# A change to a kernel

A Trainium2 kernel in raw Bass. Each change is traced through the code before it is run; then its result is given, and at the end why.

## The inputs

From the reference program:

~~~python
kernel_name = 'mk_early_fusion_d1_tok_img1024_r4_8daf4b'
~~~

The reference program's inputs, by name, type and shape:

~~~text
x: float32 [32, 3, 96, 96]
txt: float32 [32, 32, 256]
L0_tok_ln1_g: float32 [768]
L0_tok_ln1_b: float32 [768]
L0_tok_W_proj: float32 [768, 256]
L0_tok_b_proj: float32 [256]
L0_tok_ln2_g: float32 [256]
L0_tok_ln2_b: float32 [256]
L0_tok_cls_token: float32 [1, 1, 256]
L0_tok_pos_emb: float32 [1, 37, 256]
L0_attn_q_w: float32 [16, 64, 256]
L0_attn_q_b: float32 [16, 1, 64]
L0_attn_k_w: float32 [16, 64, 256]
L0_attn_k_b: float32 [16, 1, 64]
L0_attn_v_w: float32 [16, 64, 256]
L0_attn_v_b: float32 [16, 1, 64]
L0_attn_l_w: float32 [256, 1024]
L0_attn_l_b: float32 [1, 256]
L0_ffn_w_g: float32 [256, 8]
L0_ffn_c_fc: float32 [8, 256, 1024]
L0_ffn_c_proj: float32 [8, 1024, 256]
~~~

## The kernel

This version passes the check below. Parts that the changes do not touch are left out, as marked.

~~~python
from contextlib import ExitStack
import concourse.bass as bass
from concourse import mybir
F32 = mybir.dt.float32
F32R = mybir.dt.float32r
BF16 = mybir.dt.bfloat16
I32 = mybir.dt.int32
U32 = mybir.dt.uint32
ALU = mybir.AluOpType
ACT = mybir.ActivationFunctionType
AX = mybir.AxisListType.X
BATCH, SEQ, D = 32, 69, 256
NPATCH, NTXT, PD = 36, 32, 768
HEADS, HD = 16, 64
NEXP, FF, TOPK = 8, 1024, 2
TOKENS = BATCH * SEQ
CAP = TOPK * 5 * TOKENS // (4 * NEXP)
CAP += CAP % 2
EPS = 1e-5
SCALE = HD ** -0.5
KD = D // 128
# ... lines 22 to 29 stand in the diff
GROUPS = BATCH // BPG
GT = BPG * SEQ
TPG = 3
TR = GT // TPG
TILES = GROUPS * TPG
NQKV = 3 * PAIRS
UNITS = 2 * BPG
UH = HEADS // 2
UP = UH // 2
ROW = D + 1 + NEXP
NSLOT = NEXP * CAP
XR = CAP // 6
XT = CAP // XR
# ... lines 43 to 59 stand in the diff
    def of(self, f):
        if self.k is None:
            return f(self.i)
        return self.k * (f(self.i + self.span) - f(self.i)) + f(self.i)
def sweep(eng, body, n, head, tail, span):
    for i in range(head):
        body(Step(i))
    with eng.Fori(0, (n - head - tail) // span) as k:
        for i in range(head, head + span):
            body(Step(i, k, span))
    for i in range(n - tail, n):
        body(Step(i))
def wait(eng, sem, step, f):
    assert step.k is None or f(step.i) >= 0
    if step.k is not None or f(step.i) > 0:
        eng.wait_ge(sem, step.of(f))
def wait_apart(eng, sem, step, f):
    wait(eng, sem, step, f)
    if step.k is not None:
        eng.nop(nofuse=True)
def bank_uses():
    order = [("xt", 0, c) for c in range(KD)] + [("qkv", 0, c) for c in range(NQKV)]
    for g in range(GROUPS + 1):
# ... lines 83 to 85 left out
def qkv_of(u):
    first = (0, 0, 5, 8, 12, 15, 19, 22, NQKV)
    return range(first[u], first[u + 1])
def group_uses(g, u):
# ... lines 90 to 95 left out
    if g + 1 < GROUPS:
        if u == 0:
            uses += [("xt", g + 1, c) for c in range(KD)]
        uses += [("qkv", g + 1, c) for c in qkv_of(u)]
    return uses
# ... lines 101 to 107 stand in the diff
        def sb(name, shape, dt=F32, stack=ctx):
            return stack.enter_context(nc.sbuf_tensor(name, shape, dt))
        def sem(name):
            return ctx.enter_context(nc.semaphore(name))
        pair = [ctx.enter_context(nc.psum_tensor(f"pair{i}", [128, 2, 512], F32)) for i in range(2)]
        shared = [ctx.enter_context(nc.psum_tensor(f"shared{i}", [128, 512], F32)) for i in range(2)]
        vt_ps = ctx.enter_context(nc.psum_tensor("vt_ps", [128, 512], F32))
        ct_ps = ctx.enter_context(nc.psum_tensor("ct_ps", [128, 512], F32))
        ident = sb("ident", [128, 128])
        rows = sb("rows", [TR, TILES, ROW])
        xg = [sb(f"xg{i}", [XR, XT, ROW]) for i in range(2)]
        pos_sb = sb("pos_sb", [TR, TPG, D])
# ... lines 120 to 122 left out
        half = sb("half", [128, TPG])
# ... lines 124 to 127 left out
        bmem = ctx.enter_context(ExitStack())
        wq_hi = sb("wq_hi", [128, KD, NQKV * 128], F32R, bmem)
        wq_lo = sb("wq_lo", [128, KD, NQKV * 128], F32R, bmem)
        wl_hi = sb("wl_hi", [128, PAIRS, D], F32R, bmem)
        wl_lo = sb("wl_lo", [128, PAIRS, D], F32R, bmem)
        qkv = [sb(f"qkv{i}", [128, NQKV, GT], F32, bmem) for i in range(2)]
        ctx_hi = sb("ctx_hi", [128, PAIRS, GT], F32R, bmem)
        ctx_lo = sb("ctx_lo", [128, PAIRS, GT], F32R, bmem)
# ... lines 136 to 157 stand in the diff
        wl_raw = flat0[:, 0:PAIRS * D].rearrange("p (k n) -> p k n", k=PAIRS)
        at = PAIRS * D
        wp_raw = flat0[:, at:at + KP * D].rearrange("p (k n) -> p k n", k=KP)
        at += KP * D
        patch = [flat0[:, at + i * PD:at + (i + 1) * PD] for i in range(2)]
        at += 2 * PD
# ... lines 164 to 166 left out
        with ExitStack() as smem:
            xT_hi = sb("xT_hi", [128, KD, GT], F32R, smem)
            xT_lo = sb("xT_lo", [128, KD, GT], F32R, smem)
            expo = [sb(f"expo{i}", [SEQ, UH, SEQ], F32, smem) for i in range(2)]
            vals = [sb(f"vals{i}", [SEQ, UH, HD], F32, smem) for i in range(2)]
            top = sb("top", [SEQ, UH], F32, smem)
            zsum = sb("zsum", [SEQ, UH], F32, smem)
            zinv = sb("zinv", [SEQ, UH], F32, smem)
            yT = sb("yT", [128, KD, GT], F32, smem)
            x2T = sb("x2T", [128, KD, GT], F32, smem)
            xn = sb("xn", [TR, TPG, D], F32, smem)
            h2 = sb("h2", [TR, TPG, D], F32, smem)
            n_stat = sb("n_stat", [TR, TPG, 6], F32, smem)
            n_mv = sb("n_mv", [TR, TPG, 2], F32, smem)
            n_rs = sb("n_rs", [TR, TPG], F32, smem)
            m_stat = sb("m_stat", [TR, TPG, 6], F32, smem)
            m_mv = sb("m_mv", [TR, TPG, 2], F32, smem)
            m_rs = sb("m_rs", [TR, TPG], F32, smem)
        bmem.close()
        with ExitStack() as cmem:
# ... lines 187 to 190 left out
            first = sb("first", [TR, TOPK, TILES], F32, cmem)
# ... lines 192 to 214 left out
            yrow = [sb(f"yrow{i}", [XR, XT, D], F32, cmem) for i in range(2)]
        s_const, s_wp, s_small, s_wll = (sem(n) for n in ("s_const", "s_wp", "s_small", "s_wll"))
        s_wql = [sem(f"s_wql{i}") for i in range(2)]
        s_patch = [sem(f"s_patch{i}") for i in range(2)]
        s_pos, s_ident, s_wq_lo2, s_x2c = (sem(n) for n in ("s_pos", "s_ident", "s_wq_lo2", "s_x2c"))
        s_chosen = sem("s_chosen")
# ... lines 221 to 227 stand in the diff
        s_z_ln, s_zmul = sem("s_z_ln"), sem("s_zmul")
        s_wq_hi, s_wq_lo, s_wl_hi, s_wl_lo = (sem(n) for n in ("s_wq_hi", "s_wq_lo", "s_wl_hi", "s_wl_lo"))
        s_full = [sem(f"s_full{i}") for i in range(2)]
        s_free = [sem(f"s_free{i}") for i in range(2)]
        s_h, s_n_ln, s_xn, s_xT_hi, s_xT_lo, s_qkv = (sem(n) for n in ("s_h", "s_n_ln", "s_xn", "s_xT_hi", "s_xT_lo", "s_qkv"))
        s_vt, s_score, s_top, s_sub, s_exp, s_zs, s_zi, s_val, s_ctx, s_c_hi, s_c_lo = (
            sem(n) for n in ("s_vt", "s_score", "s_top", "s_sub", "s_exp", "s_zs", "s_zi", "s_val", "s_ctx", "s_c_hi", "s_c_lo"))
        s_yT, s_h2, s_m_ln, s_x2, s_x2T, s_logit, s_h2_out = (
            sem(n) for n in ("s_yT", "s_h2", "s_m_ln", "s_x2", "s_x2T", "s_logit", "s_h2_out"))
        s_pool, s_masks, s_route, s_gap, s_egap, s_rank_ps, s_fill, s_sent = (
            sem(n) for n in ("s_pool", "s_masks", "s_route", "s_gap", "s_egap", "s_rank_ps", "s_fill", "s_sent"))
        s_fcl, s_pjl, s_fc_hi, s_fc_lo, s_pj_hi, s_pj_lo = (
            sem(n) for n in ("s_fcl", "s_pjl", "s_fc_hi", "s_fc_lo", "s_pj_hi", "s_pj_lo"))
        s_xg = [sem(f"s_xg{i}") for i in range(2)]
        s_xe, s_xe_hi, s_xe_lo, s_mid, s_gelu, s_act_hi, s_act_lo, s_y, s_yrow, s_added = (
            sem(n) for n in ("s_xe", "s_xe_hi", "s_xe_lo", "s_mid", "s_gelu", "s_act_hi", "s_act_lo", "s_y", "s_yrow", "s_added"))
        def use(kind, step, shift, c):
            bank = USE[(kind, step.i + shift, c)][0]
            return bank, lambda i: USE[(kind, i + shift, c)][1]
        def f32(ap):
            return ap.bitcast(F32)
        def piece(st):
            c = st.of(lambda i: (i - 2) * PIECE)
            return slice(c, c + PIECE) if st.k is None else bass.ds(c, PIECE)
        block = ctx.enter_context(nc.Block())
        @block.sync
        def _(sp):
            sp.dma_start(wp_raw, w_proj.rearrange("(k p) n -> p k n", p=128)).then_inc(s_wp, 16)
            sp.dma_start(patch[0], patches[0]).then_inc(s_patch[0], 16)
# ... lines 257 to 259 left out
            sp.dma_start(g2_sb[:, :], ln2_g.broadcast_to([128, D])).then_inc(s_small, 16)
            sp.dma_start(b2_sb[:, :], ln2_b.broadcast_to([128, D])).then_inc(s_small, 16)
            sp.dma_start(zb_sb[:, :], b_proj.broadcast_to([128, D])).then_inc(s_small, 16)
            sp.dma_start(patch[1], patches[1]).then_inc(s_patch[1], 16)
# ... lines 264 to 310 stand in the diff
                sp.dma_start(out_tile[:, bass.ds(g * TPG, TPG), :], h2[:, :, :]).then_inc(s_h2_out, 16)
            def load_fc(e):
                sp.dma_start(raw_fc[:, :, :], c_fc[e].rearrange("o (k p) n -> p (o k) n", p=128)).then_inc(s_fcl, 16)
            def load_pj(e):
                sp.dma_start(raw_pj[:, :, :], c_proj[e].rearrange("o (k p) n -> p (o k) n", p=128)).then_inc(s_pjl, 16)
            def load_slots(e, p):
                sp.dma_start(xg[p][:, :, :],
                             slots_dram[bass.ds(e * CAP, CAP), :].rearrange("(t p) n -> p t n", p=XR))\
                  .then_inc(s_xg[p], 16)
            bank, n = USE[("logit", GROUPS - 1, 0)]
            sp.wait_ge(s_full[bank], n)
            sp.wait_ge(s_c_lo, UNITS * GROUPS)
            sp.wait_ge(s_free[0], USE[("logit", GROUPS - 1, 0)][1] - 1)
            load_fc(slice(0, 1))
            load_pj(slice(0, 1))
            sp.wait_ge(s_sent, 16 * TOPK * TILES)
            load_slots(0, 0)
            def stage_d(st):
                if st.i + 1 < NEXP:
                    nxt = st.of(lambda i: i + 1)
                    if st.i >= 1:
                        wait_apart(sp, s_added, st, lambda i: 16 * XT * i)
                    load_slots(nxt, (st.i + 1) % 2)
                    wait_apart(sp, s_fc_lo, st, lambda i: 4 * (i + 1))
                    load_fc(bass.ds(nxt, 1))
                    wait_apart(sp, s_pj_lo, st, lambda i: 4 * (i + 1))
                    load_pj(bass.ds(nxt, 1))
            sweep(sp, stage_d, NEXP, 1, 1, 2)
            sp.wait_ge(s_h2_out, 16 * GROUPS)
            sp.wait_ge(s_added, 16 * XT * NEXP)
        @block.gpsimd
        def _(pool):
            pool.memset(half[:, :], -0.5).then_inc(s_half, 1)
            pool.memset(pos_sb[:, :, :], 0.0).then_inc(s_pool, 1)
# ... lines 345 to 355 left out
                      allow_small_or_imprecise_dtypes=True).then_inc(s_masks, 1)
            pool.iota(base[:, :, :], pattern=[[CAP, NEXP], [0, TOPK * TILES]], base=FAR, channel_multiplier=0,
                      allow_small_or_imprecise_dtypes=True).then_inc(s_masks, 1)
# ... lines 359 to 364 stand in the diff
                if st.i >= 2:
                    p = st.i % 2
                    wait(pool, s_zn, st, lambda i: i - 1)
                    pool.tensor_tensor(z_row[p][:, :], z_row[p][:, :], g2_sb[:, :], ALU.mult).then_inc(s_zmul, 1)
                    wait(pool, s_zmul, st, lambda i: i - 1)
                    pool.tensor_tensor(z_row[p][:, :], z_row[p][:, :], b2_sb[:, :], ALU.add).then_inc(s_zrow, 1)
                if 1 <= st.i <= PT:
                    root(z_rs[:, :], st, s_z_ln, lambda i: 3 * i, s_z_rs)
                if st.i in PIECES:
                    w = piece(st)
# ... lines 375 to 390 stand in the diff
                    pool.wait_ge(s_pool, 3)
                pool.dma_start(slots_dram[bass.ds(e * CAP, CAP), :].rearrange("(t p) n -> p t n", p=XR),
                               xg[1][:, :, :]).then_inc(s_fill, 16)
            def root_in(st, shift):
                root(n_rs[:, :], st, s_n_ln, lambda i: 3 * (i + shift + 1), s_n_rs)
            def root_mid(st, shift):
                root(m_rs[:, :], st, s_m_ln, lambda i: 3 * (i + shift + 1), s_m_rs)
                g = st.of(lambda i: i + shift)
                wait_apart(pool, s_x2, st, lambda i: i + shift + 1)
                dst = rows[:, g * TPG:(g + 1) * TPG, 0:D] if st.k is None else rows[:, bass.ds(g * TPG, TPG), 0:D]
                pool.tensor_copy(dst, xn[:, :, :]).then_inc(s_x2c, 1)
            def stage_b(st):
                if st.i + 1 < GROUPS:
                    root_in(st, 1)
                if st.i + 2 < GROUPS:
                    add_positions(st, 2)
# ... lines 407 to 416 stand in the diff
            pool.wait_ge(s_masks, 8)
            pool.wait_ge(s_fill, 16 * NEXP)
            pool.wait_ge(s_x2c, GROUPS)
            pool.wait_ge(s_route, ROUTED)
            for n in range(TOPK * TILES):
                pool.indirect_dma_start(slots_dram, bass.IndirectOffsetOnAxis(ap=slot_ix[:, n:n + 1].bitcast(U32), axis=0),
                                        rows[:, n % TILES, :], None, bounds_check=NSLOT - 1, oob_is_err=False)\
                    .then_inc(s_sent, 16)
            def stage_d(st):
                p = st.i % 2
                wait(pool, s_added, st, lambda i: 16 * XT * i)
                if st.i == 0:
                    pool.wait_ge(s_h2_out, 16 * GROUPS)
                for t in range(XT):
                    wait_apart(pool, s_yrow, st, lambda i: XT * i + t + 1)
                    pool.indirect_dma_start(out, bass.IndirectOffsetOnAxis(ap=xg[p][:, t, D:D + 1].bitcast(U32), axis=0),
                                            yrow[p][:, t, :], None, bounds_check=TOKENS - 1, oob_is_err=False,
                                            compute_op=ALU.add).then_inc(s_added, 16)
            sweep(pool, stage_d, NEXP, 1, 1, 2)
        @block.scalar
        def _(act):
            act.wait_ge(s_wp_s, KP)
            act.activation(wp_hi, wp_g[:, :, :], ACT.Copy).then_inc(s_wp_hi, 1)
            def stage_a(st):
                if st.i < PT:
                    p = st.i % 2
                    wait(act, s_pT, st, lambda i: i + 1)
                    wait(act, s_z, st, lambda i: i - 1)
                    for h in range(2):
                        act.activation(pT_hi[p][:, 3 * h:3 * h + 3, :],
                                       pair[p][:, h, 0:384].rearrange("p (k n) -> p k n", k=3), ACT.Copy)\
                            .then_inc(s_pT_hi, 1)
                if st.i in PIECES:
# ... lines 450 to 460 stand in the diff
                act.activation(qkv[(st.i + shift) % 2][:, c, :], shared[bank][:, 0:GT], ACT.Identity,
                               bias=bq_sb[:, c:c + 1]).then_inc(s_free[bank], 1)
            def put_xT(st, shift):
                for c in range(KD):
                    bank, nth = use("xt", st, shift, c)
                    wait(act, s_full[bank], st, nth)
                    act.activation(xT_hi[:, c, :], shared[bank][:, 0:GT], ACT.Copy).then_inc(s_xT_hi, 1)
# ... lines 468 to 472 left out
            def put_ctx(st, u):
                wait(act, s_ctx, st, lambda i: UNITS * i + u + 1)
                act.activation(ctx_hi[:, UP * (u % 2):UP * (u % 2 + 1), SEQ * (u // 2):SEQ * (u // 2 + 1)],
                               ct_ps[:, 0:UP * SEQ].rearrange("p (k n) -> p k n", k=UP), ACT.Copy)\
# ... lines 477 to 483 left out
            def put_x2T(st, shift):
                for c in range(KD):
                    bank, nth = use("x2t", st, shift, c)
                    wait(act, s_full[bank], st, nth)
                    act.activation(x2T[:, c, :], shared[bank][:, 0:GT], ACT.Copy).then_inc(s_free[bank], 1)
            act.wait_ge(s_const, 48)
            act.wait_ge(s_wl_lo, 2)
            put_xT(Step(0), 0)
            for c in range(NQKV):
                put_qkv(Step(0), 0, c)
            put_exp(Step(-1), UNITS - 1)
            def stage_b(st):
                more, before = st.i + 1 < GROUPS, st.i >= 1
# ... lines 497 to 518 left out
            def split_fc(st, shift, q):
# ... lines 520 to 522 left out
                act.activation(fc_hi[:, :, w], raw_fc[:, :, w], ACT.Copy).then_inc(s_fc_hi, 1)
            def split_pj(st, q):
                wait(act, s_pjl, st, lambda i: 16 * (i + 1))
                wait(act, s_y, st, lambda i: XT * i)
                w = slice(q * KF // 4, (q + 1) * KF // 4)
                act.activation(pj_hi[:, w, :], raw_pj[:, w, :], ACT.Copy).then_inc(s_pj_hi, 1)
# ... lines 529 to 551 left out
            sweep(act, stage_d, NEXP, 1, 1, 2)
        @block.vector
        def _(dve):
# ... lines 555 to 558 left out
            dve.tensor_copy(b1_wide, b1_sb[:, :].unsqueeze(2).broadcast_to([128, KP, 128])).then_inc(s_b1w, 1)
            dve.wait_ge(s_wp_hi, 1)
            dve.tensor_tensor(wp_lo, wp_g[:, :, :], f32(wp_hi), ALU.subtract).then_inc(s_wp_lo, 1)
            def norm_patches(st, shift):
                p = (st.i + shift) % 2
                wait(dve, s_patch[p], st, lambda i: 16 * ((i + shift) // 2 + 1))
                x = patch[p]
                for h in range(2):
                    stats = dve.bn_stats(a_stat[:, h, :], x[:, h * 384:(h + 1) * 384])
                stats.then_inc(s_a_ln, 1)
                wait_apart(dve, s_a_ln, st, lambda i: 3 * (i + shift) + 1)
                dve.bn_aggr(a_mv[:, :], a_stat[:, :, :].rearrange("p a b -> p (a b)")).then_inc(s_a_ln, 1)
                wait(dve, s_a_ln, st, lambda i: 3 * (i + shift) + 2)
                dve.tensor_scalar(a_rs[:, :], a_mv[:, 1:2], EPS, None, ALU.add).then_inc(s_a_ln, 1)
            def norm_patches_end(st, shift):
                p = (st.i + shift) % 2
                x = patch[p]
                wait(dve, s_a_rs, st, lambda i: i + shift + 1)
                dve.tensor_scalar(x, x, a_mv[:, 0:1], a_rs[:, 0:1], ALU.subtract, ALU.mult).then_inc(s_pn, 1)
            def low_patches(st):
                p = st.i % 2
                for h in range(2):
                    wait(dve, s_pT_hi, st, lambda i: 2 * i + h + 1)
                    dve.tensor_tensor(pT_lo[p][:, 3 * h:3 * h + 3, :],
                                      pair[p][:, h, 0:384].rearrange("p (k n) -> p k n", k=3),
                                      f32(pT_hi[p][:, 3 * h:3 * h + 3, :]), ALU.subtract).then_inc(s_pT_lo, 1)
            def norm_z(st):
# ... lines 586 to 592 stand in the diff
                wait_apart(dve, s_z_ln, st, lambda i: 3 * (i - 1) + 1)
                dve.bn_aggr(z_mv[:, :], z_stat[:, :]).then_inc(s_z_ln, 1)
                wait(dve, s_z_ln, st, lambda i: 3 * (i - 1) + 2)
                dve.tensor_scalar(z_rs[:, :], z_mv[:, 1:2], EPS, None, ALU.add).then_inc(s_z_ln, 1)
            def norm_z_end(st):
# ... lines 598 to 603 stand in the diff
            dve.tensor_tensor(zb_sb[:, :], zb_sb[:, :], vt_ps[:, 0:D], ALU.add).then_inc(s_zb, 1)
            dve.wait_ge(s_zb, 1)
            def stage_a(st):
                if st.i + 1 < PT:
# ... lines 608 to 610 left out
                if st.i < PT:
                    low_patches(st)
                if st.i + 1 < PT:
                    norm_patches_end(st, 1)
                if 1 <= st.i <= PT:
                    norm_z(st)
                if st.i in PIECES:
                    w = piece(st)
# ... lines 619 to 651 stand in the diff
                done.then_inc(s_xn, 1)
            def low_xT(st, shift):
                for c in range(KD):
                    bank, nth = use("xt", st, shift, c)
                    wait(dve, s_xT_hi, st, lambda i: KD * (i + shift) + c + 1)
                    dve.tensor_tensor(xT_lo[:, c, :], shared[bank][:, 0:GT], f32(xT_hi[:, c, :]), ALU.subtract)\
                        .then_inc(s_xT_lo, 1)
                    dve.wait_ge(s_xT_lo, st.of(lambda i: KD * (i + shift) + c + 1))
                    dve.sem_inc(s_free[bank], 1)
            def take_max(st, u):
                sc = pair[u % 2][0:SEQ, :, 0:UP * SEQ].rearrange("s e (q k) -> s e q k", k=SEQ)
# ... lines 663 to 668 left out
                dve.tensor_tensor(ex, sc, tp.unsqueeze(3).broadcast_to([SEQ, 2, UP, SEQ]), ALU.subtract)\
                    .then_inc(s_sub, 1)
            def weigh_values(st, u):
                wait(dve, s_exp, st, lambda i: UNITS * i + u + 1)
                dve.tensor_reduce(zsum[:, :], expo[u % 2][:, :, :], AX, ALU.add).then_inc(s_zs, 1)
# ... lines 674 to 678 left out
                zi = zinv[:, :].rearrange("s (e q) -> s q e", e=2).unsqueeze(3).broadcast_to([SEQ, UP, 2, HD])
                dve.tensor_tensor(vals[u % 2][:, :, :].rearrange("s (q e) d -> s q e d", e=2),
                                  vt_ps[0:SEQ, :].rearrange("s (q e d) -> s q e d", e=2, d=HD), zi, ALU.mult)\
                    .then_inc(s_val, 1)
            def low_ctx(st, u):
                at = (slice(None), slice(UP * (u % 2), UP * (u % 2 + 1)), slice(SEQ * (u // 2), SEQ * (u // 2 + 1)))
                wait(dve, s_c_hi, st, lambda i: UNITS * i + u + 1)
                dve.tensor_tensor(ctx_lo[at], ct_ps[:, 0:UP * SEQ].rearrange("p (k n) -> p k n", k=UP),
# ... lines 687 to 693 stand in the diff
                    wait(dve, s_full[bank], st, nth)
                    src = rows[:, g * TPG + a:g * TPG + b, 0:D] if st.k is None else rows[:, bass.ds(g * TPG + a, b - a), 0:D]
                    dve.tensor_tensor(h2[:, a:b, :], shared[bank][0:TR, 0:(b - a) * D].rearrange("p (t d) -> p t d", d=D),
                                      src, ALU.add).then_inc(s_free[bank], 1)
            def norm_mid(st, shift):
# ... lines 699 to 702 left out
                for t in range(TPG):
                    stats = dve.bn_stats(m_stat[:, t, :], h2[:, t, :])
                stats.then_inc(s_m_ln, 1)
                wait_apart(dve, s_m_ln, st, lambda i: 3 * (i + shift) + 1)
                for t in range(TPG):
                    stats = dve.bn_aggr(m_mv[:, t, :], m_stat[:, t, :])
                stats.then_inc(s_m_ln, 1)
                wait(dve, s_m_ln, st, lambda i: 3 * (i + shift) + 2)
                dve.tensor_scalar(m_rs[:, :], m_mv[:, :, 1], EPS, None, ALU.add).then_inc(s_m_ln, 1)
            def norm_mid_end(st, shift):
                wait(dve, s_m_rs, st, lambda i: i + shift + 1)
                for t in range(TPG):
                    done = dve.tensor_scalar(xn[:, t, :], h2[:, t, :], m_mv[:, t, 0:1], m_rs[:, t:t + 1],
                                             ALU.subtract, ALU.mult)
                done.then_inc(s_x2, 1)
# ... lines 718 to 728 stand in the diff
            def stage_b(st):
                more, before = st.i + 1 < GROUPS, st.i >= 1
                for u in range(UNITS):
                    if u == 0 and more:
                        norm_in(st, 1)
# ... lines 734 to 740 left out
                    elif more:
                        take_max(Step(st.i + 1, st.k, st.span), 0)
# ... lines 743 to 751 left out
            sweep(dve, stage_b, GROUPS, 1, 1, 2)
            last = Step(GROUPS)
# ... lines 754 to 762 left out
            bank, n = USE[("logit", GROUPS - 1, 0)]
# ... lines 764 to 767 left out
            src = logits[:, :, :]
            for k in range(TOPK):
# ... lines 770 to 775 left out
                if k == 0:
                    link(dve.scalar_tensor_tensor(rest[:, :, :], picked, -3.0e38, src, ALU.mult, ALU.add))
                    src = rest[:, :, :]
# ... lines 779 to 786 left out
            count = vt_ps[0:TR, 0:NEXP * TOPK * TILES]
            total = ct_ps[0:TR, 0:NEXP * TOPK * TILES]
            link(dve.tensor_tensor_scan(upto[:, :], restart[:, :, :].rearrange("p e j -> p (e j)"), total, 0.0,
                                        ALU.mult, ALU.add))
            link(dve.tensor_tensor(upto[:, :], upto[:, :], total, ALU.subtract))
            link(dve.tensor_tensor(rank[:, :], upto[:, :], count, ALU.add))
            every = "p e k t -> p (e k t)"
            link(dve.tensor_scalar(kept[:, :, :, :].rearrange(every), rank[:, :], float(CAP), None, ALU.is_lt))
            sl = slot[:, :, :].rearrange("p e j -> p (e j)")
            link(dve.tensor_tensor(rank[:, :], rank[:, :], base[:, :, :].rearrange("p e j -> p (e j)"), ALU.add))
            link(dve.scalar_tensor_tensor(sl, kept[:, :, :, :].rearrange(every), -float(FAR), rank[:, :], ALU.mult, ALU.add))
            link(dve.tensor_tensor(sl, sl, chosen[:, :, :, :].rearrange(every), ALU.mult))
            link(dve.tensor_reduce(slot_f[:, :], slot[:, :, :].rearrange("p e j -> p j e"), AX, ALU.add))
            link(dve.tensor_copy(slot_ix[:, :], slot_f[:, :]))
            link(dve.tensor_tensor(kept[:, :, :, :], kept[:, :, :, :], chosen[:, :, :, :], ALU.mult))
            for k in range(TOPK):
                link(dve.tensor_tensor(wgt[:, :, k, :], kept[:, :, k, :],
                                       prob[:, k, :].unsqueeze(1).broadcast_to([TR, NEXP, TILES]), ALU.mult))
            link(dve.tensor_tensor(rows[:, :, D + 1:], wgt[:, :, 0, :].rearrange("p e t -> p t e"),
                                   wgt[:, :, 1, :].rearrange("p e t -> p t e"), ALU.add))
            assert links[0] == ROUTED
            def low_fc(st, shift, q):
                wait(dve, s_fc_hi, st, lambda i: 4 * (i + shift) + q + 1)
                w = slice(q * FF // 4, (q + 1) * FF // 4)
                dve.tensor_tensor(fc_lo[:, :, w], raw_fc[:, :, w], f32(fc_hi[:, :, w]), ALU.subtract).then_inc(s_fc_lo, 1)
            def low_pj(st, q):
                wait(dve, s_pj_hi, st, lambda i: 4 * i + q + 1)
                w = slice(q * KF // 4, (q + 1) * KF // 4)
                dve.tensor_tensor(pj_lo[:, w, :], raw_pj[:, w, :], f32(pj_hi[:, w, :]), ALU.subtract).then_inc(s_pj_lo, 1)
            def low_xe(st, shift):
                for n in range(2 * KD):
                    c, h = n // 2, n % 2
                    w = slice(h * 3 * XR, (h + 1) * 3 * XR)
                    wait(dve, s_xe_hi, st, lambda i: 2 * KD * (i + shift) + n + 1)
                    dve.tensor_tensor(xe_lo[:, c, w], (vt_ps, ct_ps)[h][:, 0:3 * XR], f32(xe_hi[:, c, w]), ALU.subtract)\
                        .then_inc(s_xe_lo, 1)
            for q in range(4):
                low_fc(Step(0), 0, q)
            low_xe(Step(0), 0)
            def stage_d(st):
                p = st.i % 2
# ... lines 828 to 835 stand in the diff
                    wait(dve, s_gelu, st, lambda i: KF * i + f + 1)
                    if f == 0:
                        wait(dve, s_y, st, lambda i: XT * i)
                    dve.tensor_copy(act_hi[:, f, :], act_f[f % 2][:, :]).then_inc(s_act_hi, 1)
                    wait(dve, s_act_hi, st, lambda i: KF * i + f + 1)
                    dve.tensor_tensor(act_lo[:, f, :], act_f[f % 2][:, :], f32(act_hi[:, f, :]), ALU.subtract)\
# ... lines 842 to 845 left out
                for t in range(XT // 2):
                    if more:
                        low_fc(st, 1, t)
                    put_y(t)
                if more:
                    low_fc(st, 1, 3)
# ... lines 852 to 857 stand in the diff
            def three(dst, terms, n_max=None):
                last = len(terms) - 1
                for n, (l_hi, l_lo, r_hi, r_lo) in enumerate(terms):
                    pe.matmul(dst, l_hi, r_hi, start=(n == 0), stop=False)
# ... lines 862 to 868 left out
            def turn_patches(st, shift):
# ... lines 870 to 872 left out
                for k in range(KP):
                    done = pe.transpose(pair[p][:, k // 3, k % 3 * 128:(k % 3 + 1) * 128],
                                        patch[p][:, k * 128:(k + 1) * 128], ident[:, :])
                done.then_inc(s_pT, 1)
# ... lines 877 to 883 left out
            turn_patches(Step(0), 0)
            pe.wait_ge(s_wp_lo, 1)
            def stage_a(st):
                if st.i + 1 < PT:
# ... lines 888 to 894 stand in the diff
                return bank
            def taken(st, kind, shift, blocks):
                for bank in range(2):
                    mine = [c for c in blocks if USE[(kind, st.i + shift, c)][0] == bank]
                    if mine:
                        wait(pe, s_free[bank], st, lambda i: USE[(kind, i + shift, mine[-1])][1])
            def ready(st, kind, nxt, shift):
                if use(kind, st, shift, KD - 1)[0] != use(nxt, st, shift, 0)[0]:
                    taken(st, kind, shift, [KD - 1])
            def turn_x(st, shift):
                wait(pe, s_xn, st, lambda i: i + shift + 1)
                for c in range(KD):
                    bank = free(st, "xt", shift, c)
                    for t in range(TPG):
# ... lines 909 to 911 left out
            def project_qkv(st, shift, c):
# ... lines 913 to 915 left out
                w = slice(c * 128, (c + 1) * 128)
                three(shared[bank][:, 0:GT], [(wq_hi[:, k, w], wq_lo[:, k, w], xT_hi[:, k, :], xT_lo[:, k, :])
                                              for k in range(KD)]).then_inc(s_full[bank], 1)
            def turn_values(st, u):
# ... lines 920 to 923 left out
                for q, c in enumerate(blocks):
                    done = pe.transpose(vt_ps[0:SEQ, q * 128:(q + 1) * 128],
                                        qkv[st.i % 2][:, c, b * SEQ:(b + 1) * SEQ], ident[:, :])
                done.then_inc(s_vt, 1)
            def score(st, u):
                b, h = u // 2, u % 2
                s = slice(b * SEQ, (b + 1) * SEQ)
# ... lines 931 to 979 left out
            pe.wait_ge(s_z1, PT)
# ... lines 981 to 988 left out
            pe.wait_ge(s_wl_lo, 2)
            score(Step(0), 0)
            def stage_b(st):
# ... lines 992 to 1037 left out
            turn_slots(Step(0), 0)
            def stage_d(st):
                wait(pe, s_xe_lo, st, lambda i: 2 * KD * (i + 1))
                wait(pe, s_fc_lo, st, lambda i: 4 * (i + 1))
                for f in range(KF):
                    wait(pe, s_gelu, st, lambda i: KF * i + f - 1)
                    w = slice(f * 128, (f + 1) * 128)
# ... lines 1045 to 1049 left out
                for t in range(XT):
                    if t == XT // 2 and st.i + 1 < NEXP:
# ... lines 1052 to 1054 left out
                    wait(pe, s_yrow, st, lambda i: XT * i + t - 1)
                    r = slice(t * XR, (t + 1) * XR)
# ... lines 1057 to 1059 left out
            sweep(pe, stage_d, NEXP, 1, 1, 2)
def kernel(x, txt, L0_tok_ln1_g, L0_tok_ln1_b, L0_tok_W_proj, L0_tok_b_proj, L0_tok_ln2_g, L0_tok_ln2_b,
           L0_tok_cls_token, L0_tok_pos_emb, L0_attn_q_w, L0_attn_q_b, L0_attn_k_w, L0_attn_k_b,
           L0_attn_v_w, L0_attn_v_b, L0_attn_l_w, L0_attn_l_b, L0_ffn_w_g, L0_ffn_c_fc, L0_ffn_c_proj):
    import numpy as np
    import concourse.bacc as bacc
    from concourse.bass_utils import run_bass_kernel_spmd
    def blocks(w):
# ... lines 1068 to 1074 stand in the diff
    b_qkv = np.concatenate([np.stack([q, k], 1).reshape(2 * PAIRS, 128), v.reshape(PAIRS, 128)]).T
    inputs = dict(
        patches=p, txt=txt, ln1_g=np.asarray(L0_tok_ln1_g).reshape(KP, 128).T,
        ln1_b=np.asarray(L0_tok_ln1_b).reshape(KP, 128).T, w_proj=L0_tok_W_proj,
        b_proj=np.asarray(L0_tok_b_proj).reshape(1, D), ln2_g=np.asarray(L0_tok_ln2_g).reshape(1, D),
        ln2_b=np.asarray(L0_tok_ln2_b).reshape(1, D), cls=np.asarray(L0_tok_cls_token).reshape(1, D),
        pos=np.asarray(L0_tok_pos_emb).reshape(NPATCH + 1, D), w_qkv=w_qkv, b_qkv=b_qkv,
        w_l=np.asarray(L0_attn_l_w).T, b_l=np.asarray(L0_attn_l_b).reshape(KD, 128).T, w_g=L0_ffn_w_g,
# ... lines 1083 to 1085 left out
    for name, a in inputs.items():
        arrays[name] = np.ascontiguousarray(a)
        args[name] = nc.dram_tensor(name, arrays[name].shape, mybir.dt.from_np(arrays[name].dtype), kind="ExternalInput").ap()
    out = nc.dram_tensor("out", (TOKENS, D), F32, kind="ExternalOutput").ap()
    program(nc, **args, out=out)
    r = run_bass_kernel_spmd(nc, [arrays], core_ids=[0])
    return r.results[0]["out"].reshape(BATCH, SEQ, D)
~~~

## The check

Each version is built for the chip and then run in the instruction-level simulator with its race detector on. The run must end, and the outputs must be finite and agree with the reference within bounds. A version can fail by a data race, a semaphore race, a deadlock, NaN or inf, wrong values, a read of memory that it has not written, or a refusal by the build. The simulator fills memory that was never written with NaN and refuses most reads of bytes that still belong to an earlier tile.

## Change 1, to the kernel above

~~~diff
--- before.py
+++ after.py
@@ -22,8 +22,7 @@
 KP = PD // 128
 KF = FF // 128
 PAIRS = HEADS // 2
-NR = 4
-PT = NPATCH // NR
+PT = BATCH * NPATCH // 128
 PIECES = range(2, 8)
 PIECE = 3 * HEADS * HD // len(PIECES)
 BPG = 4
@@ -43,17 +42,19 @@
 HALVES = ((0, CAP // 2 + CAP // 2 % 2), (CAP // 2 + CAP // 2 % 2, CAP))
 ROUTED = 28
 FAR = 1 << 20
-def pos_runs():
-    runs = []
+def runs(first, count):
+    found = []
     for b in range(BPG):
         n = 0
-        while n <= NPATCH:
-            t, r = divmod(b * SEQ + n, TR)
-            m = min(NPATCH + 1 - n, TR - r)
-            runs.append((n, r, t, m))
+        while n < count:
+            t, r = divmod(b * SEQ + first + n, TR)
+            m = min(count - n, TR - r)
+            found.append((b, n, r, t, m))
             n += m
-    return runs
-POS_RUNS = pos_runs()
+    return found
+POS_RUNS = runs(0, 1 + NPATCH)
+PATCH_RUNS = runs(1, NPATCH)
+TEXT_RUNS = runs(1 + NPATCH, NTXT)
 class Step:
     def __init__(self, i, k=None, span=1):
         self.i, self.k, self.span = i, k, span
@@ -101,7 +102,7 @@
 def program(nc, patches, txt, ln1_g, ln1_b, w_proj, b_proj, ln2_g, ln2_b, cls, pos,
             w_qkv, b_qkv, w_l, b_l, w_g, c_fc, c_proj, ident_in, out):
     USE = bank_uses()
-    h_dram = nc.dram_tensor("h_rows", (TOKENS, D), F32, kind="Internal").ap()
+    z_dram = nc.dram_tensor("patch_rows", (PT * 128, D), F32, kind="Internal").ap()
     slots_dram = nc.dram_tensor("slot_rows", (NSLOT, ROW), F32, kind="Internal").ap()
     ctx = ExitStack()
     with ctx:
@@ -136,22 +137,22 @@
         bq_sb = sb("bq_sb", [128, NQKV], F32, bmem)
         bl_sb = sb("bl_sb", [128, KD], F32, bmem)
         wg_sb = sb("wg_sb", [128, KD, NEXP], F32, bmem)
+        z_stat = sb("z_stat", [128, 6], F32, bmem)
+        z_mv = sb("z_mv", [128, 2], F32, bmem)
+        z_rs = sb("z_rs", [128, 1], F32, bmem)
+        z_row = [sb(f"z_row{i}", [128, D], F32, bmem) for i in range(2)]
+        g2_sb = sb("g2_sb", [128, D], F32, bmem)
+        b2_sb = sb("b2_sb", [128, D], F32, bmem)
+        zb_sb = sb("zb_sb", [128, D], F32, bmem)
         with ExitStack() as amem:
             pT_hi = [sb(f"pT_hi{i}", [128, KP, 128], F32R, amem) for i in range(2)]
             pT_lo = [sb(f"pT_lo{i}", [128, KP, 128], F32R, amem) for i in range(2)]
             a_stat = sb("a_stat", [128, 2, 6], F32, amem)
             a_mv = sb("a_mv", [128, 2], F32, amem)
             a_rs = sb("a_rs", [128, 1], F32, amem)
-            z_stat = sb("z_stat", [128, 6], F32, amem)
-            z_mv = sb("z_mv", [128, 2], F32, amem)
-            z_rs = sb("z_rs", [128, 1], F32, amem)
-            z_row = [sb(f"z_row{i}", [128, D], F32, amem) for i in range(2)]
             wp_g = sb("wp_g", [128, KP, D], F32, amem)
             g1_sb = sb("g1_sb", [128, KP], F32, amem)
             b1_sb = sb("b1_sb", [128, KP], F32, amem)
-            g2_sb = sb("g2_sb", [128, D], F32, amem)
-            b2_sb = sb("b2_sb", [128, D], F32, amem)
-            zb_sb = sb("zb_sb", [128, D], F32, amem)
         flat0 = qkv[0][:, :, :].rearrange("p c n -> p (c n)")
         flat1 = qkv[1][:, :, :].rearrange("p c n -> p (c n)")
         wq_raw = flat1[:, 0:KD * NQKV * 128].rearrange("p (k n) -> p k n", k=KD)
@@ -221,7 +222,7 @@
         s_a_rs, s_z_rs, s_n_rs, s_m_rs, s_half = (sem(n) for n in ("s_a_rs", "s_z_rs", "s_n_rs", "s_m_rs", "s_half"))
         s_rest_rows = sem("s_rest_rows")
         s_zdma = [sem(f"s_zdma{i}") for i in range(2)]
-        s_rows = [sem("s_rows0"), sem("s_rows_rest")]
+        s_rows = [sem(f"s_rows{i}") for i in range(2)]
         s_a_ln, s_pn, s_pT, s_pT_hi, s_pT_lo, s_z, s_z1, s_zn, s_zrow, s_wp_s, s_wp_hi, s_wp_lo, s_b1w, s_bw, s_zb = (
             sem(n) for n in ("s_a_ln", "s_pn", "s_pT", "s_pT_hi", "s_pT_lo", "s_z", "s_z1", "s_zn", "s_zrow",
                              "s_wp_s", "s_wp_hi", "s_wp_lo", "s_b1w", "s_bw", "s_zb"))
@@ -264,47 +265,42 @@
             sp.dma_start(bq_sb[:, :], b_qkv).then_inc(s_const, 16)
             sp.dma_start(bl_sb[:, :], b_l).then_inc(s_const, 16)
             sp.dma_start(wg_sb[:, :, :], w_g.rearrange("(k p) n -> p k n", p=128)).then_inc(s_const, 16)
-            h_seq = h_dram.rearrange("(b s) d -> b s d", s=SEQ)
-            sp.dma_start(h_seq[:, 0, :], cls.broadcast_to([BATCH, D])).then_inc(s_rest_rows, 16)
-            sp.dma_start(h_seq[:, 1 + NPATCH:, :], txt).then_inc(s_rest_rows, 16)
+            every = rows[:, :, 0:D].rearrange("p (g t) d -> p t g d", t=TPG)
+            txt_seq = txt.rearrange("(g b) s d -> b s g d", b=BPG)
+            for b in range(BPG):
+                t, r = divmod(b * SEQ, TR)
+                sp.dma_start(every[r:r + 1, t, :, :], cls.unsqueeze(1).broadcast_to([1, GROUPS, D])).then_inc(s_rest_rows, 16)
+            for b, n, r, t, m in TEXT_RUNS:
+                sp.dma_start(every[r:r + m, t, :, :], txt_seq[b, n:n + m, :, :]).then_inc(s_rest_rows, 16)
+            sp.dma_start(wl_raw, w_l.rearrange("(k p) n -> p k n", p=128)).then_inc(s_wll, 16)
             sp.wait_ge(s_pool, 1)
-            for n, r, t, m in POS_RUNS:
+            for _, n, r, t, m in POS_RUNS:
                 sp.dma_start(pos_sb[r:r + m, t, :], pos[n:n + m, :]).then_inc(s_pos, 16)
-            h_slot = h_dram.rearrange("(b s) d -> s b d", s=SEQ)
-            def store_rows(st):
-                j = st.of(lambda i: i - 2)
-                p = st.i % 2
-                wait_apart(sp, s_zrow, st, lambda i: i - 1)
-                for r in range(NR):
-                    sp.dma_start(h_slot[bass.ds(j * NR + (1 + r), 1), :, :],
-                                 z_row[p][r * BATCH:(r + 1) * BATCH, :]).then_inc(s_zdma[p], 16)
+            def load_rows(st, shift):
+                g = st.of(lambda i: i + shift)
+                for n in range(2):
+                    wait_apart(sp, s_zdma[(st.i + shift + n) % 2], st, lambda i: 16 * ((i + shift + n) // 2 + 1))
+                for b, n, r, t, m in PATCH_RUNS:
+                    sp.dma_start(rows[r:r + m, bass.ds(g * TPG + t, 1), 0:D],
+                                 z_dram[bass.ds((g * BPG + b) * NPATCH + n, m), :].rearrange("(m o) d -> m o d", o=1))\
+                      .then_inc(s_rows[(st.i + shift) % 2], 16)
             def stage_a(st):
                 if st.i in PIECES:
                     w = piece(st)
                     sp.dma_start(wq_raw[:, :, w], w_qkv.rearrange("(k p) n -> p k n", p=128)[:, :, w])\
                       .then_inc(s_wql[st.i % 2], 16)
-                if st.i == PT - 1:
-                    sp.dma_start(wl_raw, w_l.rearrange("(k p) n -> p k n", p=128)).then_inc(s_wll, 16)
-                if 1 <= st.i < PT:
-                    if st.i + 1 < PT:
-                        wait_apart(sp, s_pT, st, lambda i: i)
-                        j = st.of(lambda i: i + 1)
-                        sp.dma_start(patch[(st.i + 1) % 2],
-                                     patches[bass.ds(j, 1), :, :].rearrange("o p n -> (o p) n"))\
-                          .then_inc(s_patch[(st.i + 1) % 2], 16)
+                if st.i + 2 < PT:
+                    wait_apart(sp, s_pT, st, lambda i: i + 1)
+                    j = st.of(lambda i: i + 2)
+                    sp.dma_start(patch[st.i % 2], patches[bass.ds(j, 1), :, :].rearrange("o p n -> (o p) n"))\
+                      .then_inc(s_patch[st.i % 2], 16)
                 if st.i >= 2:
-                    store_rows(st)
-            sweep(sp, stage_a, PT + 2, 2, 3, 2)
-            for p in range(2):
-                sp.wait_ge(s_zdma[p], 16 * NR * ((PT + 1 - p) // 2))
-            sp.wait_ge(s_rest_rows, 32)
-            h_tile = h_dram.rearrange("(t p) d -> p t d", p=TR)
-            sp.dma_start(rows[:, 0:TPG, 0:D], h_tile[:, 0:TPG, :]).then_inc(s_rows[0], 16)
-            with sp.Fori(1, GROUPS) as g:
-                sp.dma_start(rows[:, bass.ds(g * TPG, TPG), 0:D],
-                             h_tile[:, bass.ds(g * TPG, TPG), :]).then_inc(s_rows[1], 16)
-                sp.wait_ge(s_rows[1], 16 * g)
-                sp.nop(nofuse=True)
+                    j = st.of(lambda i: i - 2)
+                    wait_apart(sp, s_zrow, st, lambda i: i - 1)
+                    sp.dma_start(z_dram[bass.ds(j * 128, 128), :], z_row[st.i % 2][:, :]).then_inc(s_zdma[st.i % 2], 16)
+                if st.i >= 3:
+                    load_rows(st, -3)
+            sweep(sp, stage_a, PT + 2, 3, 4, 2)
             out_tile = out.rearrange("(t p) d -> p t d", p=TR)
             with sp.Fori(0, GROUPS) as g:
                 sp.wait_ge(s_h2, g + 1)
@@ -359,6 +355,11 @@
             def root(rs, st, ready, f, done):
                 wait(pool, ready, st, f)
                 pool.tensor_tensor(rs, rs, half[0:rs.shape[0], 0:rs.shape[1]], ALU.pow).then_inc(done, 1)
+            def add_positions(st, shift):
+                g = st.of(lambda i: i + shift)
+                wait(pool, s_rows[(st.i + shift) % 2], st, lambda i: 16 * len(PATCH_RUNS) * ((i + shift) // 2 + 1))
+                r = rows[:, g * TPG:(g + 1) * TPG, 0:D] if st.k is None else rows[:, bass.ds(g * TPG, TPG), 0:D]
+                pool.tensor_tensor(r, r, pos_sb[:, :, :], ALU.add).then_inc(s_h, 1)
             def stage_a(st):
                 if st.i + 1 < PT:
                     root(a_rs[:, :], st, s_a_ln, lambda i: 3 * (i + 2), s_a_rs)
@@ -375,16 +376,14 @@
                     wait(pool, s_wq_hi, st, lambda i: i - 1)
                     pool.tensor_tensor(wq_lo[:, 0, w], wq_raw[:, 0, w], f32(wq_hi[:, 0, w]), ALU.subtract)\
                         .then_inc(s_wq_lo, 1)
+                if st.i == PT - 1:
+                    pool.wait_ge(s_pos, 16 * len(POS_RUNS))
+                    pool.wait_ge(s_rest_rows, 16 * (BPG + len(TEXT_RUNS)))
+                    add_positions(Step(0), 0)
             pool.wait_ge(s_half, 1)
             root(a_rs[:, :], Step(0), s_a_ln, lambda i: 3, s_a_rs)
             pool.wait_ge(s_small, 80)
-            sweep(pool, stage_a, PT + 2, 2, 3, 2)
-            pool.wait_ge(s_pos, 16 * len(POS_RUNS))
-            def add_positions(st, shift):
-                g = st.of(lambda i: i + shift)
-                wait(pool, s_rows[st.i + shift > 0], st, lambda i: 16 * max(i + shift, 1))
-                r = rows[:, g * TPG:(g + 1) * TPG, 0:D] if st.k is None else rows[:, bass.ds(g * TPG, TPG), 0:D]
-                pool.tensor_tensor(r, r, pos_sb[:, :, :], ALU.add).then_inc(s_h, 1)
+            sweep(pool, stage_a, PT + 2, 3, 4, 2)
             def fill_slots(st):
                 e = st.of(lambda i: i)
                 if st.i == 0:
@@ -407,10 +406,9 @@
                 if st.i >= 1:
                     root_mid(st, -1)
                 fill_slots(st)
-            add_positions(Step(0), 0)
             root_in(Step(0), 0)
             add_positions(Step(0), 1)
-            sweep(pool, stage_b, GROUPS, 1, 2, 1)
+            sweep(pool, stage_b, GROUPS, 1, 3, 2)
             root_mid(Step(GROUPS), -1)
             pool.iota(rows[:, :, D:D + 1].bitcast(I32), pattern=[[TR, TILES], [0, 1]], base=0, channel_multiplier=1)\
                 .then_inc(s_masks, 1)
@@ -450,11 +448,11 @@
                     w = piece(st)
                     wait(act, s_wql[st.i % 2], st, lambda i: 16 * (i // 2))
                     act.activation(wq_hi[:, :, w], wq_raw[:, :, w], ACT.Copy).then_inc(s_wq_hi, 1)
-            sweep(act, stage_a, PT + 2, 2, 3, 2)
-            act.wait_ge(s_wll, 16)
-            for c in range(2):
-                w = slice(c * 4, (c + 1) * 4)
-                act.activation(wl_hi[:, w, :], wl_raw[:, w, :], ACT.Copy).then_inc(s_wl_hi, 1)
+                if st.i in (PT - 1, PT):
+                    act.wait_ge(s_wll, 16)
+                    w = slice((st.i - PT + 1) * 4, (st.i - PT + 2) * 4)
+                    act.activation(wl_hi[:, w, :], wl_raw[:, w, :], ACT.Copy).then_inc(s_wl_hi, 1)
+            sweep(act, stage_a, PT + 2, 3, 4, 2)
             def put_qkv(st, shift, c):
                 bank, nth = use("qkv", st, shift, c)
                 wait(act, s_full[bank], st, nth)
@@ -586,7 +584,7 @@
                 p = (st.i - 1) % 2
                 z = z_row[p][:, :]
                 wait(dve, s_z, st, lambda i: i)
-                wait(dve, s_zdma[p], st, lambda i: 16 * NR * ((i - 1) // 2))
+                wait(dve, s_zdma[p], st, lambda i: 16 * ((i - 1) // 2))
                 dve.tensor_tensor(z, shared[p][:, 0:D], zb_sb[:, :], ALU.add).then_inc(s_z1, 1)
                 wait(dve, s_z1, st, lambda i: i)
                 dve.bn_stats(z_stat[:, :], z).then_inc(s_z_ln, 1)
@@ -598,6 +596,23 @@
                 z = z_row[st.i % 2][:, :]
                 wait(dve, s_z_rs, st, lambda i: i - 1)
                 dve.tensor_scalar(z, z, z_mv[:, 0:1], z_rs[:, 0:1], ALU.subtract, ALU.mult).then_inc(s_zn, 1)
+            def rows_of(st, shift):
+                g = st.of(lambda i: i + shift)
+                if st.k is None:
+                    return [rows[:, g * TPG + t, 0:D] for t in range(TPG)]
+                return [rows[:, bass.ds(g * TPG + t, 1), 0:D].rearrange("p o d -> p (o d)") for t in range(TPG)]
+            def norm_in(st, shift):
+                src = rows_of(st, shift)
+                wait(dve, s_h, st, lambda i: i + shift + 1)
+                for t in range(TPG):
+                    stats = dve.bn_stats(n_stat[:, t, :], src[t])
+                stats.then_inc(s_n_ln, 1)
+                wait_apart(dve, s_n_ln, st, lambda i: 3 * (i + shift) + 1)
+                for t in range(TPG):
+                    stats = dve.bn_aggr(n_mv[:, t, :], n_stat[:, t, :])
+                stats.then_inc(s_n_ln, 1)
+                wait(dve, s_n_ln, st, lambda i: 3 * (i + shift) + 2)
+                dve.tensor_scalar(n_rs[:, :], n_mv[:, :, 1], EPS, None, ALU.add).then_inc(s_n_ln, 1)
             norm_patches(Step(0), 0)
             norm_patches_end(Step(0), 0)
             dve.wait_ge(s_bw, 1)
@@ -619,33 +634,17 @@
                     wait(dve, s_wq_hi, st, lambda i: i - 1)
                     dve.tensor_tensor(wq_lo[:, 1, w], wq_raw[:, 1, w], f32(wq_hi[:, 1, w]), ALU.subtract)\
                         .then_inc(s_wq_lo2, 1)
-            sweep(dve, stage_a, PT + 2, 2, 3, 2)
-            for c in range(2):
-                dve.wait_ge(s_wl_hi, c + 1)
-                w = slice(c * 4, (c + 1) * 4)
-                dve.tensor_tensor(wl_lo[:, w, :], wl_raw[:, w, :], f32(wl_hi[:, w, :]), ALU.subtract)\
-                    .then_inc(s_wl_lo, 1)
-            def rows_of(st, shift):
-                g = st.of(lambda i: i + shift)
-                if st.k is None:
-                    return [rows[:, g * TPG + t, 0:D] for t in range(TPG)]
-                return [rows[:, bass.ds(g * TPG + t, 1), 0:D].rearrange("p o d -> p (o d)") for t in range(TPG)]
-            def norm_in(st, shift):
-                src = rows_of(st, shift)
-                wait(dve, s_h, st, lambda i: i + shift + 1)
-                for t in range(TPG):
-                    stats = dve.bn_stats(n_stat[:, t, :], src[t])
-                stats.then_inc(s_n_ln, 1)
-                wait_apart(dve, s_n_ln, st, lambda i: 3 * (i + shift) + 1)
-                for t in range(TPG):
-                    stats = dve.bn_aggr(n_mv[:, t, :], n_stat[:, t, :])
-                stats.then_inc(s_n_ln, 1)
-                wait(dve, s_n_ln, st, lambda i: 3 * (i + shift) + 2)
-                dve.tensor_scalar(n_rs[:, :], n_mv[:, :, 1], EPS, None, ALU.add).then_inc(s_n_ln, 1)
+                if st.i in (PT - 1, PT):
+                    dve.wait_ge(s_wl_hi, st.i - PT + 2)
+                    w = slice((st.i - PT + 1) * 4, (st.i - PT + 2) * 4)
+                    dve.tensor_tensor(wl_lo[:, w, :], wl_raw[:, w, :], f32(wl_hi[:, w, :]), ALU.subtract)\
+                        .then_inc(s_wl_lo, 1)
+                if st.i == PT:
+                    norm_in(Step(0), 0)
+            sweep(dve, stage_a, PT + 2, 3, 4, 2)
             def norm_in_end(st, shift):
                 src = rows_of(st, shift)
                 wait(dve, s_n_rs, st, lambda i: i + shift + 1)
-                wait(dve, s_x2c, st, lambda i: i + shift - 2)
                 for t in range(TPG):
                     done = dve.tensor_scalar(xn[:, t, :], src[t], n_mv[:, t, 0:1], n_rs[:, t:t + 1],
                                              ALU.subtract, ALU.mult)
@@ -687,7 +686,6 @@
                                   f32(ctx_hi[at]), ALU.subtract).then_inc(s_c_lo, 1)
             def residual(st, shift):
                 g = st.of(lambda i: i + shift)
-                wait(dve, s_h2_out, st, lambda i: 16 * (i + shift))
                 parts = ((0, 2), (2, TPG))
                 for n, (a, b) in enumerate(parts):
                     bank, nth = use("ytr", st, shift, n)
@@ -718,11 +716,12 @@
             def put_logits(st, shift):
                 g = st.of(lambda i: i + shift)
                 bank, nth = use("logit", st, shift, 0)
+                wait(dve, s_x2c, st, lambda i: i + shift + 1)
+                wait(dve, s_h2_out, st, lambda i: 16 * (i + shift + 1))
                 wait(dve, s_full[bank], st, nth)
                 dst = logits[:, g * TPG:(g + 1) * TPG, :] if st.k is None else logits[:, bass.ds(g * TPG, TPG), :]
                 dve.tensor_copy(dst, shared[bank][0:TR, 0:TPG * NEXP].rearrange("p (t e) -> p t e", e=NEXP))\
                     .then_inc(s_free[bank], 1)
-            norm_in(Step(0), 0)
             norm_in_end(Step(0), 0)
             low_xT(Step(0), 0)
             take_max(Step(0), 0)
@@ -828,8 +827,6 @@
                 col = D + 1 + st.of(lambda i: i)
                 def put_y(t):
                     wait(dve, s_y, st, lambda i: XT * i + t + 1)
-                    if t == 0:
-                        wait(dve, s_added, st, lambda i: 16 * XT * (i - 1))
                     w = xg[p][:, t, col:col + 1] if st.k is None else xg[p][:, t, bass.ds(col, 1)]
                     dve.tensor_scalar(yrow[p][:, t, :], shared[t % 2][0:XR, 0:D], w, None, ALU.mult).then_inc(s_yrow, 1)
                 for f in range(KF):
@@ -852,6 +849,9 @@
                     low_xe(st, 1)
                 for t in range(XT // 2, XT):
                     put_y(t)
+                wait(dve, s_added, st, lambda i: 16 * XT * i)
+                if st.k is not None:
+                    dve.nop(nofuse=True)
             sweep(dve, stage_d, NEXP, 1, 1, 2)
         @block.tensor
         def _(pe):
@@ -888,7 +888,7 @@
                     turn_patches(st, 1)
                 if st.i < PT:
                     project(st)
-            sweep(pe, stage_a, PT + 2, 2, 3, 2)
+            sweep(pe, stage_a, PT + 2, 3, 4, 2)
             def free(st, kind, shift, c):
                 bank, nth = use(kind, st, shift, c)
                 wait(pe, s_free[bank], st, lambda i: nth(i) - 1)
@@ -1068,7 +1068,7 @@
         return np.asarray(w).reshape(PAIRS, 128, -1)
     side = 96 // 16
     p = np.asarray(x).reshape(BATCH, 3, side, 16, side, 16).transpose(0, 2, 4, 3, 5, 1)
-    p = p.reshape(BATCH, PT, NR, PD).transpose(1, 2, 0, 3).reshape(PT, NR * BATCH, PD)
+    p = p.reshape(PT, 128, PD)
     q, k, v = blocks(L0_attn_q_w), blocks(L0_attn_k_w), blocks(L0_attn_v_w)
     w_qkv = np.concatenate([np.stack([q, k], 1).reshape(2 * PAIRS, 128, D), v]).transpose(2, 0, 1).reshape(D, NQKV * 128)
     q, k, v = blocks(L0_attn_q_b), blocks(L0_attn_k_b), blocks(L0_attn_v_b)
~~~

### Trace

1. Hunks in order.
 - `PT = BATCH * NPATCH // 128`.
 - `runs()` gives POS_RUNS, PATCH_RUNS and TEXT_RUNS.
 - `h_dram` becomes `z_dram`.
 - `z_*`, `g2_sb`, `b2_sb` and `zb_sb` move from amem to bmem.
 - `s_rows` is indexed by group parity.
 - sync: cls and txt go straight to `rows`; `wl_raw` loads early; patch loads, z stores and `load_rows` sit inside `stage_a`.
 - gpsimd: `add_positions` uses the parity semaphore, group 0 goes into stage PT-1, and the `stage_b` sweep is 1, 3, 2.
 - scalar: the wl split moves into stages PT-1 and PT.
 - vector: `s_zdma` counts shrink, `norm_in(Step(0), 0)` and wl_lo move into `stage_a`, and the `s_x2c`, `s_h2_out` and `s_added` waits move.
 - tensor: sweep numbers. Host: patches become `(PT, 128, PD)`.

2. Constants and sweeps. PT = 32*36/128 = 9, as 36/4 was. TR = 276/3 = 92, GROUPS = 8. `sweep(.., 11, 3, 4, 2)` makes head 0..2, two trips covering 3..6, tail 7..10. Pieces 2..7 include all of 3..6, and `st.i + 2 < 9` is true for 0..6, so each condition is uniform over the loop. Pool's `stage_b` sweep is 0, then 1..4 in two trips, then 5..7; `i + 2 < 8` holds throughout 1..4. Closed.

3. Do the runs cover every row?
 - PATCH_RUNS: (b0, t0, r1, 36), (b1, t0, r70, 22), (b1, t1, r0, 14), (b2, t1, r47, 36), (b3, t2, r24, 36), so length 5.
 - TEXT_RUNS: (t0, r37, 32), (t1, r14, 32), (t1, r83, 9), (t2, r0, 23), (t2, r60, 32), also 5.
 - cls rows: (0,0), (0,69), (1,46), (2,23).
 - Together that is 144 + 128 + 4 = 276 rows with no overlap. `s_rest_rows` receives 4 + 5 DMAs and pool waits for `16 * (BPG + len(TEXT_RUNS))`, the whole total.

4. Patch buffers. At i, `patch[i % 2]` takes patch i+2 after `s_pT >= i + 1`. The transpose of patch i is then complete, and it follows that patch's in-place normalisation. `norm_patches` waits 16*((i+1)//2+1) on its parity; the previous load of that parity must have landed for the transpose to happen. One load per parity semaphore is in flight.

5. z stores. At i, tile i-2 is stored from `z_row[i % 2]` after `s_zrow >= i - 1`. DVE rewrites the row of parity (i-1)%2 only after `16 * ((i - 1) // 2)`, the number of earlier tiles of that parity. So stores of one parity are also one at a time.

6. Does `load_rows` read z tiles that have landed? Group g needs z rows 144g to 144g+143. g=0 touches tiles 0 and 1; g=3 (432..575) tiles 3 and 4; g=7 (1008..1151) tiles 7 and 8. The code waits on both parities for tiles g and g+1. At i=3 that is `s_zdma[0] >= 16`, `s_zdma[1] >= 16`; tile 1 was issued a line earlier. At i=10 tiles 7 and 8 give 64 and 80. The DRAM read-after-write is closed.

7. `s_rows` next. The increments are `.then_inc(s_rows[(st.i + shift) % 2], 16)`, five DMAs per group: group 0 at i=3, group 1 at i=4, group 2 at i=5, group 4 at i=7, group 6 at i=9. The wait is `16 * len(PATCH_RUNS) * ((i + shift) // 2 + 1)`: 80 on `s_rows[0]` for group 0, 160 for group 2. Can group 2's DMAs be in flight together with group 0's? Before issuing group 2, sync waits in `stage_a` only on `s_pT`, `s_zrow` and `s_zdma`. Those come from PE's transposes, pool's z arithmetic and the z stores. None is a wait on `s_rows`.

8. Does anything reach `s_rows` indirectly? Its first printed consumer is pool's `add_positions(Step(0), 0)` at stage PT-1 = 8. Pool finishes stages 3..7 beforehand without touching it, so `s_zrow` reaches 6 and sync at i=7 can issue group 4. Hence groups 0, 2 and 4, fifteen DMAs, may all have been issued on `s_rows[0]` when pool waits for 80. The Trainium skill's DMA page says completion is not FIFO per issuing engine, and that two DMAs in flight sharing a semaphore let a later one's early engine increments fill the count. As no wait on `s_rows` orders group 2's increments after group 0's, the race detector may count the threshold 80 as met partly by group 2's.

9. Does the old code have the same shape? There group 0 had its own semaphore, and the loop did `sp.wait_ge(s_rows[1], 16 * g)` after every load, so one was in flight. `s_wql` also shares a parity semaphore, but it is throttled: pool's piece i waits `s_wq_hi`, pool's stage i+1 then raises `s_zrow` to i, and sync waits for that before stage i+2. The removed wait in the rows loop has no replacement, so the suspicion stands.

10. Early `norm_in` writes `n_stat` in smem while amem may be live. amem is 12288 + 60 + 6144 + 48 = 18540 bytes. `n_stat` begins at 4416+4416+4096+96+2208+2208+3072+3072 = 23584. No overlap, thanks to moving `z_*` out. For space, printed tensors sum to 41756 + 141516 + 23800 = 207072 bytes against about 208 KiB; lines 120-122 and 124-127 are left out, so the total cannot be formed.

11. Early `wl_raw` fills floats 0..2047 of `flat0`; wp_raw is 2048..3583 and patches 3584..5119. Lines 164-166 are left out. Act stages 8 and 9 raise `s_wl_hi` to 1 and 2, and DVE waits those in the same stages. `norm_in` at DVE stage 9 needs `s_h >= 1` from pool stage 8, which needs sync stage 3: no cycle.

12. Moved waits. `put_logits` now waits `s_x2c >= g + 1` and `s_h2_out >= 16*(g+1)`; its position against `norm_in_end` and `residual` is in lines left out. In `stage_d`, the closing wait `16 * XT * i` precedes stage i+1, which writes the yrow buffer last used in stage i-1: exactly that count. Pool starts a stage's adds only after all earlier ones, so this count is unambiguous.

13. Weighing. The one established fault is the `s_rows` sharing among same-parity groups in flight. It exists in the ordering graph whatever the timing, and the first reader is pool's group 0 wait. The semaphore ambiguity is met first, before the rows read. The forecast is a semaphore race on `s_rows`.

Verdict before the run: it fails with a semaphore race (chance of passing: 13 in 100).

### Result

The version failed with a semaphore race.

~~~text
SemaphoreRace: Pool (I-588) waits for semaphore $121 s_rows0 >= 80, which can be met by SP (I-155) (incremented it to 16), SP (I-170) (incremented it to 32), SP (I-185) (incremented it to 48), SP (I-200) (incremented it to 64), SP (I-219) (incremented it to 80) and also by SP (I-343) (incremented it to 176), SP (I-344) (incremented it to 192), SP (I-345) (incremented it to 208), SP (I-346) (incremented it to 224), SP (I-347) (incremented it to 240): on hardware the wait may pass after either.
~~~

## Trying a fix

Steps 7 and 8 found it: Pool's `s_rows0 >= 80` counts group 0's five loads, and SP's 176 to 240 are group 4's, issued without a wait on `s_rows` for earlier groups. Each group's loads must wait for the previous same-parity group; waiting for `s_h` would deadlock with Pool's stage 8.

~~~diff
--- before.py
+++ after.py
@@ -281,4 +281,5 @@
                 for n in range(2):
                     wait_apart(sp, s_zdma[(st.i + shift + n) % 2], st, lambda i: 16 * ((i + shift + n) // 2 + 1))
+                wait_apart(sp, s_rows[(st.i + shift) % 2], st, lambda i: 16 * len(PATCH_RUNS) * ((i + shift) // 2))
                 for b, n, r, t, m in PATCH_RUNS:
                     sp.dma_start(rows[r:r + m, bass.ds(g * TPG + t, 1), 0:D],
~~~

SP now waits for 80, 160 and 240 before groups 2, 4 and 6 on `s_rows0`, and likewise on `s_rows1`, so later increments follow those that Pool counts. The first loop trip waits for 0. Only SP's own loads must land, so no cycle arises. The moved `s_x2c` and `s_h2_out` waits rest on left-out lines and remain the main risk, a moderate one. Chance of passing: 80 in 100.

The patched version passed the check.

The run confirms that the added wait cures the fault: later loads of one parity start only after a wait for the earlier ones' count on `s_rows`. Sync's later stages stand behind the wait. The moved `s_x2c` and `s_h2_out` waits rest on left-out lines and were not tested alone, and the patched version was not run on a chip.

## Why change 1 failed

The rule behind the report is in the Trainium skill's DMA page: completion is not FIFO per issuing engine, and DMAs in flight on one semaphore can fill each other's count; here no wait on `s_rows` ordered the later groups' increments after group 0's. The passing kernel gave group 0 its own semaphore and waited `sp.wait_ge(s_rows[1], 16 * g)` after every later load.

The trace in hindsight. Step 7 decided it by finding no `s_rows` dependence before group 2; step 8 carried it to group 4, and step 9 rightly named the wait that was lost. The pass of the patched version shows that the check accepts the space total left open in step 10 and the moved `s_x2c` and `s_h2_out` waits left open in step 12; both rested on left-out lines. No second fault showed.

To carry over. When several batches of DMA loads count on one semaphore, check that each later batch is ordered after the consumer's wait for the earlier batch, or after the increments which that wait counts, either by a wait on the issuing engine or through other engines. Otherwise the consumer's threshold can be met by later increments.
